# Causal self plus context cross attention, then shared and routed expert feed-forward

A Trainium2 kernel in raw Bass, and a series of changes to it. Each change is traced through the code, then its result is given.

The kernel normalizes each batch, projects it into bf16 part stacks and values, and runs attention in four groups of four heads over a causal key set and a context key set. TensorE forms scores in PSUM, VectorE takes row maxima two groups ahead, ScalarE exponentiates, and GpSimd stages values in `vaug`, masks the diagonal and adds the two attention results. Work on the previous batch (output projection, residual, second normalization, router) runs between attention steps through one shared PSUM bank. A shared-expert pass over 16 token tiles and a pass over 39 routed row tiles follow, with expert weights selected by an index loaded from `emap`. All engines and DMAs are ordered by hand-counted semaphores, many of them advanced at the start so that ring waits have one formula.

## The inputs

The reference program's inputs, by name, type and shape:

~~~text
x: float32 [4, 512, 256]
ctx_512: float32 [4, 512, 128]
g_xattn: float32 [1]
g_ffn: float32 [1]
L0_xattn_Wk: float32 [256, 256]
L0_xattn_bk: float32 [256]
L0_xattn_Wq: float32 [256, 256]
L0_xattn_bq: float32 [256]
L0_xattn_Wv: float32 [256, 256]
L0_xattn_bv: float32 [256]
L0_xattn_Wck: float32 [128, 256]
L0_xattn_bck: float32 [256]
L0_xattn_Wcq: float32 [256, 256]
L0_xattn_bcq: float32 [256]
L0_xattn_Wcv: float32 [128, 256]
L0_xattn_bcv: float32 [256]
L0_xattn_Wp: float32 [256, 256]
L0_xattn_bp: float32 [256]
L0_ffn_Wg: float32 [256, 8]
L0_ffn_Ws1: float32 [256, 512]
L0_ffn_Ws3: float32 [256, 512]
L0_ffn_Ws2: float32 [512, 256]
L0_ffn_We1: float32 [8, 256, 512]
L0_ffn_We3: float32 [8, 256, 512]
L0_ffn_We2: float32 [8, 512, 256]
~~~

## The kernel

This version passes the check below. Parts that the changes do not touch are left out, as marked.

~~~python
from contextlib import ExitStack
import concourse.bass as bass
import numpy as np
from concourse import mybir
F32 = mybir.dt.float32
BF16 = mybir.dt.bfloat16
I32 = mybir.dt.int32
ALU = mybir.AluOpType
ACT = mybir.ActivationFunctionType
AX = mybir.AxisListType.X
P = 128
BATCH, SEQ, DM, DC = 4, 512, 256, 128
HEADS, HD = 16, 16
EXPERTS, FF, TOPK = 8, 512, 2
KT = DM // P
QT = SEQ // P
TOK = BATCH * SEQ
NTILE = TOK // P
G = 4
SLOTS = 6
ROWS = HD * SLOTS
STACKED = ROWS + 2
SCALE = float(HD) ** -0.5
EPS = 1e-5
NEG = -1e30
RTILES = (TOK * TOPK + EXPERTS * (P - 1)) // P
XW = DM + 2
FT = FF // P
TR_BANK = (0, 1, 2)
MM_BANK, MM_RING = 4, 4
A_BANK = 0
B_BANK = 4
O_BANK, MISC_BANK = 6, 7
DOWN_BANK = 6
OUTPUTS = [("split", 0, 0), ("split", 0, 1), ("split", 1, 0), ("split", 1, 1), ("value", 0, 0), ("value", 0, 1),
           ("split", 2, 0), ("split", 2, 1), ("split", 3, 0), ("split", 3, 1), ("value", 1, 0), ("value", 1, 1)]
NSPLIT = sum(o[0] == "split" for o in OUTPUTS)
NVALUE = len(OUTPUTS) - NSPLIT
SPLIT_RING = 4
Q_PARTS = (0, 0, 0, 1, 1, 2)
K_PARTS = (0, 1, 2, 0, 1, 0)
def build(nc, x, ctx_in, w_proj, w_cross, w_out, part_bias, row_params, Wg, Ws1, Ws3, Ws2, We1, We3, We2, out):
    with ExitStack() as ctx:
        def sb(name, shape, dt=F32):
            return ctx.enter_context(nc.sbuf_tensor(name, shape, dt))
        def sem(name):
            return ctx.enter_context(nc.semaphore(name))
        stacks = nc.dram_tensor("stacks", [BATCH, 4, 3, HD, HEADS, SEQ], BF16).ap()
        maxrows = nc.dram_tensor("maxrows", [BATCH * G, 2, G * QT, 2, P], BF16).ap()
        shared_rows = nc.dram_tensor("shared_rows", [TOK, DM], F32).ap()
        routed_rows = nc.dram_tensor("routed_rows", [RTILES * P, XW], F32).ap()
        ps = ctx.enter_context(nc.psum_tensor("ps", [P, 8, 512], F32))
# ... lines 53 to 69 left out
        V = sb("V", [P, BATCH, 2, QT, DM])
        NW = EXPERTS + 1
# ... lines 72 to 74 left out
        def cut(words):
            at[0] += words
            assert at[0] <= w_words
            return arena[:, at[0] - words:at[0]]
        stk = cut(G * 4 * G * SEQ // 2).bitcast(BF16).rearrange("p (s t h q) -> p s t h q", s=G, t=4, h=G)
        ONE_PAIR = float(np.uint32(0x3F803F80).view(np.float32))
        stk_pairs = arena[ROWS:STACKED, 0:G * 4 * G * SEQ // 2].rearrange("p (s y t w) -> p s y t w", s=G, y=2, t=2)
        def key_ones(half):
            return stk_pairs[:, 2 * half:2 * half + 2, :, 1].rearrange("p s y w -> p (s y) w")
# ... lines 84 to 92 left out
        def cut2(words):
            at2[0] += words
            assert at2[0] <= s2_words, at2[0]
            return arena2[:, at2[0] - words:at2[0]]
# ... lines 97 to 116 left out
        Y = cut2(QT * DM).rearrange("p (t c) -> p t c", t=QT)
        YT = cut2(KT * SEQ).rearrange("p (k t) -> p k t", k=KT)
# ... lines 119 to 132 left out
        def rcut(words):
            rat[0] += words
            assert rat[0] <= BATCH * 2 * QT * DM - NTILE * XW
            return rt[:, rat[0] - words:rat[0]]
        NE = NTILE * EXPERTS
        def rcut3():
            return rcut(NE).rearrange("p (n e) -> p n e", n=NTILE)
# ... lines 140 to 155 left out
        NC_I = max(RTILES, NTILE, EXPERTS)
# ... lines 157 to 168 left out
        def ahead(name, n):
            return sem(name), n
# ... lines 171 to 188 left out
        STACK_DMAS = 16 * 4 * 3
# ... lines 190 to 221 left out
        gated_ready = sem("gated_ready")
        hid_ready, HID0 = ahead("hid_ready", 2)
        ht_done = sem("ht_done")
        hT_ready, HT0 = ahead("hT_ready", 1)
        down_done, DOWN0 = ahead("down_done", 2)
        yout_ready, YO0 = ahead("yout_ready", 2)
        row_out = sem("row_out")
        ROW0 = 32
        pool_waited = sem("pool_waited")
        dve_waited = sem("dve_waited")
        row_added = sem("row_added")
        add_turn, ADD0 = ahead("add_turn", 2)
        assert RTILES % (BATCH - 1) == 0
        PAD_TILES = RTILES // (BATCH - 1)
        routed_tiles = routed_rows.rearrange("(t p) c -> p t c", p=P)
        x_tiles = x.rearrange("(n p) c -> p n c", p=P)
        ctx_tiles = ctx_in.rearrange("(n p) c -> p n c", p=P)
        out_tiles = out.rearrange("(n p) c -> n p c", p=P)
        block = ctx.enter_context(nc.Block())
        def key_tile(v):
            y, j = (1, v) if v < QT else (0, v - QT)
            return y, j, (0 if y else P * j)
        def a_unit(k):
            y, r = (1, k) if k < 8 else (0, k - 8)
            qt, pair = r // 2, r % 2
            return y, qt, pair, (SEQ if y else P * (qt + 1))
        JOBS = [("max", 0), ("prev", "y"), ("prev", "yt0"), ("prev", "yt1"), ("prev", "z0"), ("y", 0, 1), ("prev", "z1"),
                ("max", 1), ("y", 0, 0), ("y", 1, 1),
                ("max", 2), ("y", 1, 0), ("prev", "rt0"), ("prev", "rt1"), ("prev", "logits"), ("y", 2, 1),
                ("max", 3), ("y", 2, 0), ("y", 3, 1)]
        PREV_JOBS = [j for j in JOBS if j[0] == "prev"]
        def job(b, *what):
            if isinstance(b, int) and b == BATCH:
                return len(JOBS) * BATCH - len(PREV_JOBS) + PREV_JOBS.index(what)
            n = JOBS.index(what)
            if isinstance(b, int) and b == 0:
                return 1 + [j for j in JOBS if j not in PREV_JOBS].index(what)
            if isinstance(b, int) and b == BATCH - 1 and n > JOBS.index(("max", G - 1)):
                n -= 1
            return len(JOBS) * b + n + 1 - len(PREV_JOBS)
        @block.sync
        def _(sp):
            for b in range(BATCH):
                sp.dma_start(xall[:, 4 * b:4 * b + 4, :], x_tiles[:, 4 * b:4 * b + 4, :]).then_inc(x_in[b], 16)
                if b == 0:
                    sp.dma_start(ctx_sb, ctx_tiles).then_inc(ctx_loaded, 16)
            for r in range(SPLIT_RING):
                sp.sem_inc(parts_out[r], PARTS0)
            sp.sem_inc(mrow_out, MROW0)
            sp.sem_inc(row_out, ROW0)
            per_batch = 16 * (NSPLIT // SPLIT_RING)
            def load_stack(b, g):
                for t in range(4):
                    at_slot = 0
                    for run in (((0, 0, 0), (1, 1), (2,)) if t % 2 == 0 else ((0, 1, 2), (0, 1), (0,))):
                        dst = stk[HD * at_slot:HD * (at_slot + len(run)), g, t]
# ... lines 278 to 310 left out
            with sp.Fori(0, BATCH - 1) as b:
                for g in range(G):
                    max_rows(G * b + g + 1, (g + 1) % 2, (g + 1) % G)
                    sp.wait_ge(av_done, AV0 + 8 * (G * b + g) + 8)
                    load_stack(b + 1, g)
                    if g == 1:
# ... lines 317 to 322 left out
            ro = routed_rows.rearrange("(n p) c -> n p c", p=P)
            sp.wait_ge(shared_in, 16)
            for t in range(4):
                sp.dma_start(xrow[:, t, 0:DM], sh[t]).then_inc(row_in[t], 16)
            sp.wait_ge(av_done, AV0 + 8 * G * BATCH)
            for t in range(NTILE):
                r = t % 4
                sp.wait_ge(yout_ready, YO0 + t + 1)
                sp.dma_start(out_tiles[t], yout[:, r % 2]).then_inc(row_out, 16)
                if t + 4 < NTILE:
                    sp.wait_ge(shared_in, 16 * ((t + 4) // QT + 1))
                    sp.dma_start(xrow[:, r, 0:DM], sh[t + 4]).then_inc(row_in[r], 16)
                else:
                    if r == 0:
                        sp.wait_ge(scattered, 16 * 2 * NTILE)
# ... lines 338 to 343 left out
                for r in range(4):
                    sp.wait_ge(add_turn, ADD0 + 4 * i + r + 1)
                    sp.dma_start(xrow[:, r], ro[4 * i + r + 4]).then_inc(row_in[r], 16)
            for t in range((RTILES - 4) // 4 * 4 + 4, RTILES):
                sp.wait_ge(add_turn, ADD0 + t - 4 + 1)
                sp.dma_start(xrow[:, t % 4], ro[t]).then_inc(row_in[t % 4], 16)
            sp.wait_ge(row_out, ROW0 + 16 * NTILE)
            sp.wait_ge(dummy_out, 16)
            sp.wait_ge(row_added, 16 * RTILES)
        @block.scalar
        def _(act):
            for t in range(4):
                act.dma_start(wproj[:, t], w_proj[:, t]).then_inc(proj_in[t], 16)
# ... lines 357 to 367 left out
            def copy_transposes(b, k):
                act.wait_ge(tr_done, TR0 + 3 * b + k + 1)
                dst = xnT[:, k] if k < 2 else ctxT
                act.copy(dst, ps[:, TR_BANK[k]]).then_inc(trT_ready, 1)
            def projections_batch(b, last):
                n = 0
                for i, (kind, t, half) in enumerate(OUTPUTS):
# ... lines 375 to 400 left out
            def high_rows(b, u, r, *what):
                act.wait_ge(misc_ready, MR0 + (job(b, *what) if what else 0) + 1)
                if what:
                    act.wait_ge(mrow_out, MROW0 + 16 * (u - 1))
                act.activation(mrow[:, r, 0], ps[0:32, MISC_BANK, 0:P], ACT.Copy, scale=-1.0).then_inc(mrow_high, 1)
            def exponentials(b, g, v):
                y, j, q0 = key_tile(v)
                step = 8 * (G * b + g) + v
                act.wait_ge(av_done, AV0 + step - 3)
                for h in range(G):
                    act.wait_ge(b_scores, 4 * step + h + 1)
                    act.activation(prob[:, v % 4, h, q0:SEQ], ps[:, B_BANK + h % 2, q0:SEQ], ACT.Exp,
                                   scale=SCALE).then_inc(exp_done, 1)
            def copy_o(b, g, y):
                u = G * b + g
                act.wait_ge(av_done, AV0 + 8 * u + (4 if y else 8))
                if g:
                    act.wait_ge(misc_ready, MR0 + job(b, "y", g - 1, y) + 1)
                elif not (isinstance(b, int) and b == 0):
                    act.wait_ge(misc_ready, MR0 + (job(b - 1, "y", G - 1, 1) if y else job(b, "prev", "y")) + 1)
                act.copy(osb[:, y], ps[:, O_BANK]).then_inc(o_copied, 1)
            def columns_out(b, name):
                act.wait_ge(misc_ready, MR0 + job(b, "prev", name) + 1)
                act.copy(YT[:, int(name[-1])], ps[:, MISC_BANK]).then_inc(misc_free, 1)
            def router_exp(b):
                act.wait_ge(misc_ready, MR0 + job(b, "prev", "logits") + 1)
                act.activation(expz[:, bass.ds(QT * (b - 1), QT)].rearrange("p n e -> p (n e)"),
                               ps[:, MISC_BANK, 0:QT * EXPERTS], ACT.Exp, scale=-1.0).then_inc(misc_free, 1)
            def store_rows(b):
                act.wait_ge(xr_ready, QT * b)
                act.dma_start(shared_rows.rearrange("(n p) c -> p n c", p=P)[:, bass.ds(QT * (b - 1), QT)],
                              xr[:, NTILE - QT:NTILE, 0:DM] if b is BATCH else xstage).then_inc(shared_in, 16)
            def attention_batch(b, first, last):
                for g in range(G):
                    for v in range(8):
                        exponentials(b, g, v)
                        if v == 1 and g > 0:
                            copy_o(b, g - 1, 0)
                        elif v == 1 and not first:
                            copy_o(b - 1, G - 1, 0)
                        if v == 1 and not (last and g == G - 1):
                            high_rows(b, G * b + g + 1, (g + 1) % 2, "max", g)
                        if v == 5:
                            copy_o(b, g, 1)
                        if not first and v in (3, 4) and g in (0, 2):
                            columns_out(b, ("yt" if g == 0 else "rt") + str(v - 3))
                        if not first and (g, v) == (2, 5):
                            router_exp(b)
                        if not first and (g, v) == (2, 3):
                            store_rows(b)
# ... lines 451 to 455 left out
            copy_o(BATCH - 1, G - 1, 0)
            def copy_rows(t, r):
                act.wait_ge(xt_done, t + 1)
                act.wait_ge(up_done, UP0 + 2 * t - 2)
                act.copy(xT[:, r % 2].rearrange("p k t -> p (k t)"), ps[:, 0, 0:DM]).then_inc(xT_ready, 1)
            def tanh(t, r):
                act.wait_ge(up_done, UP0 + 2 * t + 1)
                act.wait_ge(hid_ready, HID0 + t - 1)
                act.activation(th[:, r % 2], ps[:, 1 + r % 2], ACT.Tanh, scale=0.5).then_inc(tanh_done, 1)
            def copy_hidden(t, r):
                act.wait_ge(ht_done, t + 1)
                act.wait_ge(down_done, DOWN0 + t - 1)
                act.copy(hT[:, r % 2].rearrange("p f t -> p (f t)"), ps[:, 5]).then_inc(hT_ready, 1)
            def routed_out(rt, r):
                act.wait_ge(down_done, DOWN0 + NTILE + rt + 1)
                act.wait_ge(add_turn, ADD0 + rt - 1)
                act.activation(yout[:, r % 2], ps[:, DOWN_BANK, 0:DM], ACT.Copy,
                               scale=xrow[:, r, DM + 1:DM + 2]).then_inc(yout_ready, 1)
            def step(t, r, todo):
                if todo >= 3:
                    copy_rows(t + 2, r + 2)
                if todo >= 2:
                    tanh(t + 1, r + 1)
                copy_hidden(t, r)
            copy_rows(0, 0)
            copy_rows(1, 1)
            tanh(0, 0)
            for t in range(NTILE):
                step(t, t % 4, 3)
                if t == 0:
                    columns_out(BATCH, "yt0")
                    columns_out(BATCH, "yt1")
                if t == 3:
                    store_rows(BATCH)
                    columns_out(BATCH, "rt0")
                    columns_out(BATCH, "rt1")
                if t == 4:
                    router_exp(BATCH)
            act.wait_ge(row_out, ROW0 + 16 * NTILE)
            with act.Fori(0, (RTILES - 2) // 4) as i:
                for r in range(4):
                    step(NTILE + 4 * i + r, r, 3)
                    routed_out(4 * i + r, r)
            for rt in range((RTILES - 2) // 4 * 4, RTILES):
                step(NTILE + rt, rt % 4, min(3, RTILES - rt))
                routed_out(rt, rt % 4)
        @block.vector
        def _(dve):
# ... lines 504 to 509 left out
            for n in range(NTILE):
                if n % 4 == 0:
                    dve.wait_ge(x_in[n // 4], 16)
                dve.bn_stats(stats[:, n], xall[:, n]).then_inc(stats_done, 1)
                if n % 4 == 3:
                    for m in range(n - 3, n + 1):
                        dve.wait_ge(stats_done, m + 1)
                        dve.bn_aggr(mv[:, m], stats[:, m]).then_inc(aggr_done, 1)
            def low_part(b, n):
                r = n % SPLIT_RING
                dve.wait_ge(split_rest, REST0 + NSPLIT * b + n + 1)
                dve.wait_ge(split_mid, NSPLIT * b + n + 1)
                dve.tensor_tensor(parts[:, r, 2], rest[:, n % 2], parts[:, r, 1], ALU.subtract).then_inc(split_low, 1)
            def normalize_x(b):
                dve.wait_ge(rstd_step, 2 * b + 2)
                dve.wait_ge(tr_done, TR0 + 3 * b - 1)
                for t in range(4):
                    dve.tensor_scalar(xn[:, t], xall[:, 4 * b + t], mv[:, 4 * b + t, 0:1], rstd[:, bass.ds(4 * b + t, 1)],
                                      ALU.subtract, ALU.mult).then_inc(xn_ready, 1)
# ... lines 529 to 557 left out
            def unit_max(u, r, k):
                y, qt, pair, keys = a_unit(k)
                dve.wait_ge(a_scores, 16 * u + k + 1)
                slot = A_BANK + 2 * (k % 2)
                dve.tensor_reduce(maxes[:, r, y, 2 * pair:2 * pair + 2, qt], ps[:, slot:slot + 2, 0:keys], AX,
                                  ALU.max).then_inc(a_maxed, 1)
            def middle_rows(u, r):
                dve.wait_ge(mrow_high, u + 1)
                dve.scalar_tensor_tensor(out=mrow[:, r, 1], in0=ps[0:32, MISC_BANK, 0:P], scalar=-1.0, in1=mrow[:, r, 0],
                                         op0=ALU.mult, op1=ALU.subtract).then_inc(mrow_ready, 1)
                dve.wait_ge(mrow_ready, u + 1)
                dve.sem_inc(misc_free, 1)
            def normalize(u, y, number):
                dve.wait_ge(misc_ready, MR0 + number + 1)
                rows = ps[:, MISC_BANK].rearrange("p (q h c) -> p q h c", q=QT, h=G)
                done = 2 * u + (1 if y else 2)
                dve.reciprocal(recip[:, y], rows[:, :, :, HD]).then_inc(recip_done, 1)
                dve.wait_ge(recip_done, done)
                dve.wait_ge(y_added, YA0 + u)
                dve.tensor_tensor(ynorm[:, y], rows[:, :, :, 0:HD],
                                  recip[:, y].unsqueeze(3).to_broadcast([P, QT, G, HD]), ALU.mult).then_inc(ynorm_ready, 1)
                dve.wait_ge(ynorm_ready, done)
                dve.sem_inc(misc_free, 1)
            def residual(b, half):
                dve.wait_ge(misc_ready, MR0 + job(b, "prev", f"z{half}") + 1)
                dve.wait_ge(xb_ready, b)
                tiles = xall[:, bass.ds(QT * (b - 1) + 2 * half, 2)]
                dve.scalar_tensor_tensor(out=tiles, in0=ps[:, MISC_BANK].rearrange("p (t c) -> p t c", t=2),
                                         scalar=tanh_g[:, 0:1], in1=tiles, op0=ALU.mult, op1=ALU.add).then_inc(misc_free, 1)
            def second_stats(b):
                dve.wait_ge(misc_free, MISC0 + job(b, "prev", "z1") + 1)
                dve.sem_inc(dve_waited, 1)
                for t in range(QT):
                    dve.bn_stats(stats[:, t], xall[:, QT * (b - 1) + t]).then_inc(stats2_done, 1)
                for t in range(QT):
                    dve.wait_ge(stats2_done, QT * (b - 1) + t + 1)
                    dve.sem_inc(dve_waited, 1)
                    dve.bn_aggr(mv[:, t], stats[:, t]).then_inc(aggr2_done, 1)
            def second_rows(b, half):
                dve.wait_ge(v_staged, G * b)
                dve.wait_ge(rstd2_step, 2 * b)
                for t in range(2 * half, 2 * half + 2):
                    n = QT * (b - 1) + t
                    dve.tensor_scalar(xr[:, n, 0:DM] if b is BATCH else xstage[:, t], xall[:, n], mv[:, t, 0:1],
                                      rstd[:, t:t + 1], ALU.subtract, ALU.mult).then_inc(xr_ready, 1)
            def attention_batch(b, first, last):
                for g in range(G):
                    for v in range(8):
                        if not (last and g >= 2):
                            unit_max(G * b + g + 2, g % 2, 2 * v)
                            unit_max(G * b + g + 2, g % 2, 2 * v + 1)
                        if v == 1 and not (last and g == G - 1):
                            middle_rows(G * b + g + 1, (g + 1) % 2)
                        if v == 2 and g > 0:
                            normalize(G * b + g - 1, 0, job(b, "y", g - 1, 0))
                        elif v == 2 and not first:
                            normalize(G * b - 1, 0, job(b, "prev", "y"))
                        if v == 6:
                            normalize(G * b + g, 1, job(b, "y", g, 1))
                        if not first and g == 0 and v in (5, 7):
                            residual(b, (v - 5) // 2)
                        if not first and (g, v) == (1, 3):
                            second_stats(b)
                        if not first and g == 2 and v < 2:
                            second_rows(b, v)
# ... lines 623 to 633 left out
            def chain(ins):
                steps_done[0] += 1
                ins.then_inc(route_step, 1)
                dve.wait_ge(route_step, steps_done[0])
            def over_e(t):
                return t.unsqueeze(2).to_broadcast([P, NTILE, EXPERTS])
# ... lines 640 to 688 left out
            def hidden(t, r):
                a, b_ = ps[:, 1 + r % 2], ps[:, 3 + r % 2]
                dve.wait_ge(tanh_done, t + 1)
                dve.scalar_tensor_tensor(out=gated[:, r % 2], in0=th[:, r % 2], scalar=1.0, in1=a, op0=ALU.add,
                                         op1=ALU.mult).then_inc(gated_ready, 1)
                dve.wait_ge(gated_ready, t + 1)
                dve.wait_ge(up_done, UP0 + 2 * t + 2)
                dve.tensor_tensor(hid[:, r % 2], gated[:, r % 2], b_, ALU.mult).then_inc(hid_ready, 1)
            def shared_out(t, r):
                dve.wait_ge(down_done, DOWN0 + t + 1)
                dve.wait_ge(row_out, ROW0 + 16 * (t - 1))
                dve.scalar_tensor_tensor(out=yout[:, r % 2], in0=ps[:, DOWN_BANK, 0:DM], scalar=ffn_c[:, 0:1],
                                         in1=xall[:, t], op0=ALU.mult, op1=ALU.add).then_inc(yout_ready, 1)
            hidden(0, 0)
            for t in range(NTILE):
                hidden(t + 1, t + 1)
                if t == 1:
# ... lines 706 to 723 left out
        def _(pool):
# ... lines 725 to 743 left out
            def alone():
                pool.sem_inc(pool_waited, 1)
# ... lines 746 to 756 left out
            with pool.Fori(0, BATCH) as b:
                pool.wait_ge(tr_done, TR0 + 3 * b)
                pool.tensor_copy(ctx_b, ctx_sb[:, bass.ds(4 * b, 4)]).then_inc(ctx_staged, 1)
                for n in range(NSPLIT):
                    pool.wait_ge(split_rest, REST0 + NSPLIT * b + n + 1)
                    alone()
                    pool.tensor_scalar(parts[:, n % SPLIT_RING, 1], rest[:, n % 2], 1.0, None,
                                       ALU.mult).then_inc(split_mid, 1)
            pool.wait_ge(mm_done, MM0 + BATCH * len(OUTPUTS))
            pool.memset(vaug, 0.0).then_inc(vaug_clear, 1)
            pool.wait_ge(vaug_clear, 1)
            pool.memset(vaug[:, :, :, :, HD:HD + 1], 1.0).then_inc(vaug_clear, 1)
            pool.wait_ge(vaug_clear, 2)
            pool.wait_ge(value_ready, VAL0 + BATCH * NVALUE)
            pool.wait_ge(tbp_ready, 1)
            def add_types(b, g):
                u = G * b + g
                pool.wait_ge(ynorm_ready, 2 * u + 2)
                if g == 0 and not (isinstance(b, int) and b == 0):
                    pool.wait_ge(misc_ready, MR0 + job(b, "prev", "yt1") + 1)
                cols = Y[:, :, G * HD * g:G * HD * (g + 1)].rearrange("p q (h d) -> p q h d", h=G)
                pool.tensor_tensor(cols, ynorm[:, 0], ynorm[:, 1], ALU.add).then_inc(y_added, 1)
            def second_rstd(b):
                pool.wait_ge(aggr2_done, QT * b)
                alone()
                r_b = rstd[:, 0:QT]
                pool.tensor_tensor(r_b, mv[:, 0:QT, 1], eps_c[:].to_broadcast([P, QT]),
                                   ALU.add).then_inc(rstd2_step, 1)
                pool.wait_ge(rstd2_step, 2 * b - 1)
                alone()
                pool.tensor_tensor(r_b, r_b, minus_half[:].to_broadcast([P, QT]), ALU.pow).then_inc(rstd2_step, 1)
            def attention_batch(b, first):
                for g in range(G):
                    u = G * b + g
                    pool.wait_ge(av_done, AV0 + 8 * u - 8)
                    pool.tensor_copy(vaug[:, g % 2, :, :, 0:HD], V[:, b, :, :, G * HD * g:G * HD * (g + 1)].rearrange(
                        "p y j (h d) -> p (y j) h d", h=G)).then_inc(v_staged, 1)
                    if g > 0:
                        add_types(b, g - 1)
                    elif not first:
                        add_types(b - 1, G - 1)
                    if g == 1:
                        tiles = xall[:, bass.ds(4 * b, 4)]
                        pool.tensor_tensor(tiles, tiles, tbp[:].unsqueeze(1).to_broadcast([P, 4, DM]),
                                           ALU.add).then_inc(xb_ready, 1)
                    for v in range(4, 8):
                        _y, j, q0 = key_tile(v)
                        pool.wait_ge(exp_done, EXP0 + 4 * (8 * u + v) + 4)
                        alone()
                        diag = prob[:, v % 4, :, q0:q0 + P]
                        pool.affine_select(out=diag, in_=diag, compare_op=ALU.is_ge, fill=0.0, base=0,
                                           pattern=[[0, G], [1, P]], channel_multiplier=-1).then_inc(masked, 1)
                    if g == 1 and not first:
                        second_rstd(b)
                    if g == 2 and not first:
                        pool.wait_ge(xr_ready, QT * b)
                        pool.wait_ge(shared_in, 16 * b)
                        pool.tensor_copy(xr[:, bass.ds(QT * (b - 1), QT), 0:DM], xstage).then_inc(xr_kept, 1)
            attention_batch(0, True)
            with pool.Fori(1, BATCH - 1) as b:
                attention_batch(b, False)
            attention_batch(BATCH - 1, False)
            add_types(BATCH - 1, G - 1)
            pool.iota(consts_i, pattern=[[1, NC_I]], base=0, channel_multiplier=0).then_inc(route_const, 1)
            pool.iota(tok_i, pattern=[[P, NTILE]], base=0, channel_multiplier=1).then_inc(route_const, 1)
            pool.wait_ge(route_const, 2)
            pool.tensor_scalar(order_e, consts_i[:, 0:EXPERTS], -1.0, float(EXPERTS), ALU.mult, ALU.add).then_inc(row_tail, 1)
            pool.tensor_scalar(steps, consts_i[:, 0:NTILE], float(P), None, ALU.mult).then_inc(row_tail, 1)
            pool.tensor_scalar(tile_no, consts_i[:, 0:RTILES], 1.0, None, ALU.mult).then_inc(row_tail, 1)
            pool.memset(ones_e, 1.0).then_inc(row_tail, 1)
            pool.memset(restart, 1.0).then_inc(row_tail, 1)
# ... lines 828 to 830 left out
            pool.wait_ge(slots_ready, 1)
            pool.wait_ge(xr_ready, NTILE)
            pool.wait_ge(xr_kept, BATCH - 1)
            pool.wait_ge(pad_out, 16 * (BATCH - 1))
            pool.tensor_copy(xr[:, :, DM].bitcast(I32), tok_i).then_inc(row_tail, 1)
            for k in range(2):
                pool.wait_ge(slots_ready, k + 1)
                if k:
                    pool.wait_ge(scattered, 16 * NTILE)
                pool.tensor_copy(xr[:, :, DM + 1], wts[:, k]).then_inc(row_tail, 1)
                pool.wait_ge(row_tail, 7 + k)
                for n in range(NTILE):
                    pool.indirect_dma_start(out=routed_rows[:, :], out_offset=bass.IndirectOffsetOnAxis(
                        ap=slot_i[:, k, n:n + 1].bitcast(mybir.dt.uint32), axis=0), in_=xr[:, n, :], in_offset=None).then_inc(scattered, 16)
            pool.wait_ge(row_out, ROW0 + 16 * NTILE)
            pool.wait_ge(dummy_out, 16)
            def add_rows(rt, r):
                pool.wait_ge(yout_ready, YO0 + NTILE + rt + 1)
                alone()
                pool.indirect_dma_start(out=out[:, :], out_offset=bass.IndirectOffsetOnAxis(
                    ap=xrow[:, r, DM:DM + 1].bitcast(mybir.dt.uint32), axis=0), in_=yout[:, r % 2], in_offset=None,
                    compute_op=ALU.add).then_inc(row_added, 16)
                pool.wait_ge(row_added, 16 * (rt + 1))
                pool.sem_inc(add_turn, 1)
            with pool.Fori(0, RTILES // 4) as i:
# ... lines 856 to 860 left out
        def _(pe):
# ... lines 862 to 865 left out
            def to_columns(b, k):
                pe.wait_ge(trT_ready, TRT0 + 3 * b + k - 2)
                src = xn if k < 2 else ctx_b
                for t in range(QT):
                    mm = pe.transpose(ps[:, TR_BANK[k], P * t:P * t + P], src[:, t, P * (k % 2):P * (k % 2) + P], ident[:])
                mm.then_inc(tr_done, 1)
            WEIGHT_ORDER = [("split", 0), ("split", 1), ("split", 2), ("value", 0), ("split", 3)]
            SPLITS = [i for i, o in enumerate(OUTPUTS) if o[0] == "split"]
            VALUES = [i for i, o in enumerate(OUTPUTS) if o[0] == "value"]
            def x_to_columns(b):
                pe.wait_ge(xn_ready, 4 * b + 4)
                to_columns(b, 0)
                to_columns(b, 1)
# ... lines 879 to 916 left out
            pe.wait_ge(late_in, 32)
            def score_unit(u, b, g, k):
                y, qt, pair, keys = a_unit(k)
                pe.wait_ge(a_maxed, AMAX0 + 16 * u + k - 1)
                slot = A_BANK + 2 * (k % 2)
                for s in range(2):
                    h = 2 * pair + s
                    mm = pe.matmul(ps[:, slot + s, 0:keys], stk[0:ROWS, g, 2 * y, h, P * qt:P * qt + P],
                                   stk[0:ROWS, g, 2 * y + 1, h, 0:keys], start=True, stop=bool(y))
                    if not y:
                        mm = pe.matmul(ps[:, slot + s, keys - P:keys], ident_b[:], causal_b[:], start=False, stop=True)
                mm.then_inc(a_scores, 1)
            def key_scores(b, g, v, heads):
                y, j, q0 = key_tile(v)
                for h in heads:
                    pe.wait_ge(exp_done, EXP0 + 4 * (8 * (G * b + g) + v) + h - 1)
                    pe.matmul(ps[:, B_BANK + h % 2, q0:SEQ], stk[0:STACKED, g, 2 * y + 1, h, P * j:P * j + P],
                              stk[0:STACKED, g, 2 * y, h, q0:SEQ], start=True, stop=True).then_inc(b_scores, 1)
            def times_values(b, g, v):
                y, j, q0 = key_tile(v)
                u = G * b + g
                if v == 0:
                    pe.wait_ge(v_staged, u + 1)
                if j == 0:
                    pe.wait_ge(o_copied, OC0 + 2 * u + (0 if y else 1))
                pe.wait_ge(exp_done, EXP0 + 4 * (8 * u + v) + 4)
                if not y:
                    pe.wait_ge(masked, 4 * u + j + 1)
                for h in range(G):
                    mm = pe.matmul(ps[32 * h:32 * h + 32, O_BANK, q0:SEQ], vaug[:, g % 2, v, h], prob[:, v % 4, h, q0:SEQ],
                                   start=j == 0, stop=j == QT - 1)
                mm.then_inc(av_done, 1)
            def max_to_rows(u, r, wait_job):
                pe.wait_ge(a_maxed, AMAX0 + 16 * u + 16)
                pe.wait_ge(misc_free, MISC0 + wait_job)
                pe.transpose(ps[0:32, MISC_BANK, 0:P], maxes[:, r].rearrange("p y h q -> p (y h q)"),
                             ident[:]).then_inc(misc_ready, 1)
            def o_to_rows(u, y, number):
                pe.wait_ge(o_copied, OC0 + 2 * u + (1 if y else 2))
                pe.wait_ge(misc_free, MISC0 + number)
                for t in range(QT):
                    mm = pe.transpose(ps[:, MISC_BANK, P * t:P * t + P], osb[:, y, P * t:P * t + P], ident[:])
                mm.then_inc(misc_ready, 1)
            def y_to_columns(b, k):
                pe.wait_ge(y_added, YA0 + G * b)
                pe.wait_ge(misc_free, MISC0 + job(b, "prev", f"yt{k}"))
                for t in range(QT):
                    mm = pe.transpose(ps[:, MISC_BANK, P * t:P * t + P], Y[:, t, P * k:P * k + P], ident[:])
                mm.then_inc(misc_ready, 1)
# ... lines 966 to 973 left out
            def normed_to_columns(b, k):
                pe.wait_ge(xr_ready, QT * b)
                pe.wait_ge(misc_free, MISC0 + job(b, "prev", f"rt{k}"))
                for t in range(QT):
                    rows = (xr[:, NTILE - QT + t] if b is BATCH else xstage[:, t])[:, P * k:P * k + P]
                    mm = pe.transpose(ps[:, MISC_BANK, P * t:P * t + P], rows, ident[:])
                mm.then_inc(misc_ready, 1)
# ... lines 981 to 987 left out
            def attention_batch(b, first, last):
                for g in range(G):
                    ahead_g, ahead_b = (g + 2) % G, b + (g + 2) // G
                    pe.wait_ge(stack_in[g], STACK_DMAS * (b + 1))
                    pe.wait_ge(max_in[g], 32 * (b + 1))
                    if not (last and g >= 2):
                        pe.wait_ge(stack_in[ahead_g], STACK_DMAS * (ahead_b + 1))
                    for v in range(8):
                        key_scores(b, g, v, (0, 1))
                        if v >= 2:
                            times_values(b, g, v - 2)
                        elif g > 0:
                            times_values(b, g - 1, 6 + v)
                        elif not first:
                            times_values(b - 1, G - 1, 6 + v)
                        key_scores(b, g, v, (2, 3))
                        if not (last and g >= 2):
                            score_unit(G * b + g + 2, ahead_b, ahead_g, 2 * v)
                            score_unit(G * b + g + 2, ahead_b, ahead_g, 2 * v + 1)
                        if v == 1 and not (last and g == G - 1):
                            max_to_rows(G * b + g + 1, (g + 1) % 2, job(b, "max", g))
                        if v == 2 and g > 0:
                            o_to_rows(G * b + g - 1, 0, job(b, "y", g - 1, 0))
                        elif v == 2 and not first:
                            o_to_rows(G * b - 1, 0, job(b, "prev", "y"))
                        if v == 6:
                            o_to_rows(G * b + g, 1, job(b, "y", g, 1))
                        if not first and g == 0:
                            if v in (3, 4):
                                y_to_columns(b, v - 3)
                            if v in (5, 7):
                                project_out(b, (v - 5) // 2)
                        if not first and g == 2:
                            if v in (3, 4):
                                normed_to_columns(b, v - 3)
                            if v == 5:
                                router(b)
# ... lines 1025 to 1037 left out
            o_to_rows(G * BATCH - 1, 0, job(BATCH, "prev", "y"))
            def rows_to_columns(t, r, turn):
                pe.wait_ge(row_in[r], 16 * turn)
                pe.wait_ge(xT_ready, XT0 + t)
                for k in range(KT):
                    mm = pe.transpose(ps[:, 0, P * k:P * k + P], xrow[:, r, P * k:P * k + P], ident[:])
                mm.then_inc(xt_done, 1)
            def up(t, r, e, turn_hidden=None):
                pe.wait_ge(xT_ready, XT0 + t + 1)
                pe.wait_ge(hid_ready, HID0 + t - 1)
                for m in range(2):
                    if m and turn_hidden:
                        turn_hidden()
                    for k in range(KT):
                        mm = pe.matmul(ps[:, 1 + 2 * m + r % 2], xT[:, r % 2, k], w13[:, e, m, k], start=k == 0, stop=k == KT - 1)
                    mm.then_inc(up_done, 1)
            def hidden_to_columns(t, r):
                pe.wait_ge(hid_ready, HID0 + t + 1)
                pe.wait_ge(hT_ready, HT0 + t)
                for f in range(FT):
                    mm = pe.transpose(ps[:, 5, P * f:P * f + P], hid[:, r % 2, P * f:P * f + P], ident[:])
                mm.then_inc(ht_done, 1)
            def down(t, r, e):
                pe.wait_ge(hT_ready, HT0 + t + 1)
                pe.wait_ge(yout_ready, YO0 + t)
                for f in range(FT):
                    mm = pe.matmul(ps[:, DOWN_BANK, 0:DM], hT[:, r % 2, f], w2[:, e, f], start=f == 0, stop=f == FT - 1)
                mm.then_inc(down_done, 1)
            pe.wait_ge(shared_w_in, 16 * 3)
            rows_to_columns(0, 0, 1)
            rows_to_columns(1, 1, 1)
            up(0, 0, EXPERTS)
            for t in range(NTILE):
                rows_to_columns(t + 2, (t + 2) % 4, (t + 2) // 4 + 1)
                if t + 1 < NTILE:
                    up(t + 1, t + 1, EXPERTS, lambda: hidden_to_columns(t, t))
                else:
                    pe.wait_ge(emap_ready, 1)
                    pe.wait_ge(expert_w_in, 16 * 3 * EXPERTS)
                    first = pe.value_load(emap[0:1, 0:1], min_val=0, max_val=EXPERTS - 1)
                    up(t + 1, t + 1, first, lambda: hidden_to_columns(t, t))
                if t == 0:
                    y_to_columns(BATCH, 0)
                if t == 1:
                    project_out(BATCH, 0)
                if t == 3:
                    normed_to_columns(BATCH, 0)
                if t == 4:
# ... lines 1086 to 1093 left out
                if t == 5:
                    pe.wait_ge(chosen_ready, 1)
                    flat = chosen_b.rearrange("p e n -> p (e n)")
                    pe.matmul(ps[:, MISC_BANK, 0:NE], before_b[:], flat, start=True, stop=True)
                    pe.matmul(ps[:, MISC_BANK, NE:2 * NE], ones_b[:], flat, start=True, stop=True).then_inc(counts_done, 1)
            turns = NTILE // 4
            def expert(rt):
                return pe.value_load(emap[0:1, bass.ds(rt, 1)], min_val=0, max_val=EXPERTS - 1)
            with pe.Fori(0, (RTILES - 2) // 4) as i:
                for r in range(4):
                    rt = 4 * i + r
                    rows_to_columns(NTILE + rt + 2, (r + 2) % 4, turns + i + 1 + (r + 2) // 4)
                    up(NTILE + rt + 1, r + 1, expert(rt + 1), lambda: hidden_to_columns(NTILE + rt, r))
                    down(NTILE + rt, r, expert(rt))
            for rt in range((RTILES - 2) // 4 * 4, RTILES):
                if rt + 2 < RTILES:
                    rows_to_columns(NTILE + rt + 2, (rt + 2) % 4, turns + (rt + 2) // 4 + 1)
                if rt + 1 < RTILES:
                    up(NTILE + rt + 1, rt + 1, expert(rt + 1), lambda: hidden_to_columns(NTILE + rt, rt))
                else:
                    hidden_to_columns(NTILE + rt, rt)
                down(NTILE + rt, rt, expert(rt))
def _layout(inputs):
    import numpy as np
    a = {name: np.asarray(v) for name, v in inputs.items()}
    def attn(name):
        return a["L0_xattn_" + name]
    def by_dim(w):
        return w.reshape(w.shape[:-1] + (HEADS, HD)).swapaxes(-1, -2).reshape(w.shape)
    def rows(w):
        return w.reshape(-1, P, w.shape[-1]).transpose(1, 0, 2)
    arrays = {
        "x": a["x"].reshape(TOK, DM),
        "ctx": a["ctx_512"].reshape(TOK, DC),
        "w_proj": np.stack([rows(by_dim(attn("Wq"))), rows(by_dim(attn("Wk"))), rows(by_dim(attn("Wcq"))),
                            rows(attn("Wv"))], 1),
        "w_cross": np.stack([by_dim(attn("Wck")), attn("Wcv")], 1),
        "w_out": rows(attn("Wp")),
        "part_bias": np.stack([by_dim(attn(n)).reshape(KT, P).T for n in ("bq", "bk", "bcq", "bck")], 1),
        "row_params": np.concatenate([attn("bv"), attn("bcv"), attn("bp"), a["g_xattn"], a["g_ffn"]]),
    }
    for name in ("Wg", "Ws1", "Ws3", "Ws2", "We1", "We3", "We2"):
        arrays[name] = a["L0_ffn_" + name]
    return {name: np.ascontiguousarray(v) for name, v in arrays.items()}
def kernel(**inputs):
# ... lines 1139 to 1143 left out
    for name, a in _layout(inputs).items():
        arrays[f"in_{name}"] = a
        args.append(nc.dram_tensor(f"in_{name}", a.shape, mybir.dt.from_np(a.dtype), kind="ExternalInput").ap())
    args.append(nc.dram_tensor("out_0", (TOK + P, DM), F32, kind="ExternalOutput").ap())
# ... lines 1148 to 1151 left out
~~~

## The check

Each version is built for the chip and then run in the instruction-level simulator with its race detector on. The run must end, and the outputs must be finite and agree with the reference within bounds. A version can fail by a data race (a PSUM bank conflict among them), a semaphore race, a deadlock, NaN or inf, wrong values, a read of memory that it has not written, or a refusal by the build. The simulator fills memory that was never written with NaN and refuses most reads of bytes that still belong to an earlier tile.

## Change 1, to the kernel above

This one passes the check and is taken as given; a later change starts from it.

~~~diff
--- before.py
+++ after.py
@@ -241,6 +241,10 @@
         def key_tile(v):
             y, j = (1, v) if v < QT else (0, v - QT)
             return y, j, (0 if y else P * j)
+        def b_bank(b, g, h):
+            if isinstance(b, int) and b == BATCH - 1 and g >= 2:
+                return (B_BANK + h if h < 2 else A_BANK + h - 2), 4
+            return B_BANK + h % 2, 2
         def a_unit(k):
             y, r = (1, k) if k < 8 else (0, k - 8)
             qt, pair = r // 2, r % 2
~~~

## Change 2, on top of change 1

~~~diff
--- before.py
+++ after.py
@@ -413,7 +413,7 @@
                 act.wait_ge(av_done, AV0 + step - 3)
                 for h in range(G):
                     act.wait_ge(b_scores, 4 * step + h + 1)
-                    act.activation(prob[:, v % 4, h, q0:SEQ], ps[:, B_BANK + h % 2, q0:SEQ], ACT.Exp,
+                    act.activation(prob[:, v % 4, h, q0:SEQ], ps[:, b_bank(b, g, h)[0], q0:SEQ], ACT.Exp,
                                    scale=SCALE).then_inc(exp_done, 1)
             def copy_o(b, g, y):
                 u = G * b + g
@@ -476,11 +476,11 @@
                 act.activation(yout[:, r % 2], ps[:, DOWN_BANK, 0:DM], ACT.Copy,
                                scale=xrow[:, r, DM + 1:DM + 2]).then_inc(yout_ready, 1)
             def step(t, r, todo):
-                if todo >= 3:
-                    copy_rows(t + 2, r + 2)
                 if todo >= 2:
                     tanh(t + 1, r + 1)
                 copy_hidden(t, r)
+                if todo >= 3:
+                    copy_rows(t + 2, r + 2)
             copy_rows(0, 0)
             copy_rows(1, 1)
             tanh(0, 0)
@@ -930,12 +930,12 @@
                     if not y:
                         mm = pe.matmul(ps[:, slot + s, keys - P:keys], ident_b[:], causal_b[:], start=False, stop=True)
                 mm.then_inc(a_scores, 1)
-            def key_scores(b, g, v, heads):
+            def key_scores(b, g, v, h):
                 y, j, q0 = key_tile(v)
-                for h in heads:
-                    pe.wait_ge(exp_done, EXP0 + 4 * (8 * (G * b + g) + v) + h - 1)
-                    pe.matmul(ps[:, B_BANK + h % 2, q0:SEQ], stk[0:STACKED, g, 2 * y + 1, h, P * j:P * j + P],
-                              stk[0:STACKED, g, 2 * y, h, q0:SEQ], start=True, stop=True).then_inc(b_scores, 1)
+                bank, ring = b_bank(b, g, h)
+                pe.wait_ge(exp_done, EXP0 + 4 * (8 * (G * b + g) + v) + h + 1 - ring)
+                pe.matmul(ps[:, bank, q0:SEQ], stk[0:STACKED, g, 2 * y + 1, h, P * j:P * j + P],
+                          stk[0:STACKED, g, 2 * y, h, q0:SEQ], start=True, stop=True).then_inc(b_scores, 1)
             def times_values(b, g, v):
                 y, j, q0 = key_tile(v)
                 u = G * b + g
@@ -996,18 +996,23 @@
                     pe.wait_ge(max_in[g], 32 * (b + 1))
                     if not (last and g >= 2):
                         pe.wait_ge(stack_in[ahead_g], STACK_DMAS * (ahead_b + 1))
+                    else:
+                        pe.wait_ge(a_maxed, AMAX0 + 16 * G * BATCH)
                     for v in range(8):
-                        key_scores(b, g, v, (0, 1))
+                        key_scores(b, g, v, 0)
+                        if not (last and g >= 2):
+                            score_unit(G * b + g + 2, ahead_b, ahead_g, 2 * v)
+                        key_scores(b, g, v, 1)
                         if v >= 2:
                             times_values(b, g, v - 2)
                         elif g > 0:
                             times_values(b, g - 1, 6 + v)
                         elif not first:
                             times_values(b - 1, G - 1, 6 + v)
-                        key_scores(b, g, v, (2, 3))
+                        key_scores(b, g, v, 2)
                         if not (last and g >= 2):
-                            score_unit(G * b + g + 2, ahead_b, ahead_g, 2 * v)
                             score_unit(G * b + g + 2, ahead_b, ahead_g, 2 * v + 1)
+                        key_scores(b, g, v, 3)
                         if v == 1 and not (last and g == G - 1):
                             max_to_rows(G * b + g + 1, (g + 1) % 2, job(b, "max", g))
                         if v == 2 and g > 0:
@@ -1072,7 +1077,6 @@
             rows_to_columns(1, 1, 1)
             up(0, 0, EXPERTS)
             for t in range(NTILE):
-                rows_to_columns(t + 2, (t + 2) % 4, (t + 2) // 4 + 1)
                 if t + 1 < NTILE:
                     up(t + 1, t + 1, EXPERTS, lambda: hidden_to_columns(t, t))
                 else:
@@ -1080,6 +1084,7 @@
                     pe.wait_ge(expert_w_in, 16 * 3 * EXPERTS)
                     first = pe.value_load(emap[0:1, 0:1], min_val=0, max_val=EXPERTS - 1)
                     up(t + 1, t + 1, first, lambda: hidden_to_columns(t, t))
+                rows_to_columns(t + 2, (t + 2) % 4, (t + 2) // 4 + 1)
                 if t == 0:
                     y_to_columns(BATCH, 0)
                 if t == 1:
@@ -1104,18 +1109,21 @@
             def expert(rt):
                 return pe.value_load(emap[0:1, bass.ds(rt, 1)], min_val=0, max_val=EXPERTS - 1)
             with pe.Fori(0, (RTILES - 2) // 4) as i:
+                this = expert(4 * i)
                 for r in range(4):
                     rt = 4 * i + r
+                    after = expert(rt + 1)
+                    up(NTILE + rt + 1, r + 1, after, lambda: hidden_to_columns(NTILE + rt, r))
                     rows_to_columns(NTILE + rt + 2, (r + 2) % 4, turns + i + 1 + (r + 2) // 4)
-                    up(NTILE + rt + 1, r + 1, expert(rt + 1), lambda: hidden_to_columns(NTILE + rt, r))
-                    down(NTILE + rt, r, expert(rt))
+                    down(NTILE + rt, r, this)
+                    this = after
             for rt in range((RTILES - 2) // 4 * 4, RTILES):
-                if rt + 2 < RTILES:
-                    rows_to_columns(NTILE + rt + 2, (rt + 2) % 4, turns + (rt + 2) // 4 + 1)
                 if rt + 1 < RTILES:
                     up(NTILE + rt + 1, rt + 1, expert(rt + 1), lambda: hidden_to_columns(NTILE + rt, rt))
                 else:
                     hidden_to_columns(NTILE + rt, rt)
+                if rt + 2 < RTILES:
+                    rows_to_columns(NTILE + rt + 2, (rt + 2) % 4, turns + (rt + 2) // 4 + 1)
                 down(NTILE + rt, rt, expert(rt))
 def _layout(inputs):
     import numpy as np
~~~

The change takes score banks from `b_bank`, with a ring of four late in the last batch, interleaves `score_unit` with `key_scores`, and reorders the feed-forward steps. Two things are to be checked: whether each `key_scores` write follows the `exponentials` read of its bank's previous scores, including where the ring length changes, and whether `rows_to_columns`, `up` and `copy_rows` wait on one another without a cycle.

`times_values` waits for `EXP0 + 4 * (8 * u + v) + 4` before using a step's four heads, so `EXP0 + n` means n finished exponentials. Number the steps 8 * (G * b + g) + v. Step 111 closes group 1 of batch 3 with ring 2, and its head 2, exponential 447, is read from bank `B_BANK + h % 2`, which is 4.

Step 112 opens group 2. Its head 0 gets bank 4 again but ring 4, so the PE waits for 448 + 0 + 1 - 4 = 445 exponentials. Its preceding score wait, for head 3 of step 111, asked for 446, and the added `a_maxed` wait counts VectorE reductions. Nothing there covers number 447. Head 1 repeats the fault on bank 5, asking for 446 where 448 are needed, but is issued later.

In the feed-forward part, `up(t + 1)` and `rows_to_columns(t + 2)` need `copy_rows(t + 1)` from the preceding `step`, and `copy_rows(t + 2)` needs `rows_to_columns(t + 2)` and `up(t)`; no cycle forms. The break is the ring change: the PE writes bank 4 while ScalarE may still read it.

Verdict: it fails with a data race.

Result: the version failed with a data race.

~~~text
PsumBankConflict: PSUM bank conflict (core 0): PE WRITE(ps) and the earlier Activation READ(ps) both use PSUM bank 4, partitions 0-31, and nothing orders them: the earlier instruction is Activation instruction #589 and engine PE is only synchronized with Activation instructions through #588. Two engines may not access one 2048-byte PSUM bank within the same 32-partition quadrant at the same time, reads included and whether or not their bytes overlap (here partitions 0-127 on Activation and 0-127 on PE): the bank is one single-ported RAM per partition and the hardware does not arbitrate. On trn2 the NEFF runs to completion and NRT reports TRAINIUM_NC_ERROR_TYPE_PSUM_COLLISION (NRT_EXEC_COMPLETED_WITH_ERR, code 1004), a colliding read can return corrupted data and a colliding Activation or DVE write is mostly dropped; measured for every pairing of a PE write, an Activation read or write and a DVE read or write in one block, clean across quadrants and across banks. Order the two with a semaphore wait, or put them on different banks. (neuron-cc's scheduler fences such pairs, in a pass concourse does not run; Tile serializes the accesses to each PSUM bank.)
[cut]
~~~

## Change 3, to the kernel above

~~~diff
--- before.py
+++ after.py
@@ -598,8 +598,8 @@
                 dve.wait_ge(rstd2_step, 2 * b)
                 for t in range(2 * half, 2 * half + 2):
                     n = QT * (b - 1) + t
-                    dve.tensor_scalar(xr[:, n, 0:DM] if b is BATCH else xstage[:, t], xall[:, n], mv[:, t, 0:1],
-                                      rstd[:, t:t + 1], ALU.subtract, ALU.mult).then_inc(xr_ready, 1)
+                    dve.tensor_scalar(xr[:, n, 0:DM] if b is BATCH else xstage[:, t], xall[:, n], mv[:, n, 0:1],
+                                      rstd[:, bass.ds(n, 1)], ALU.subtract, ALU.mult).then_inc(xr_ready, 1)
             def attention_batch(b, first, last):
                 for g in range(G):
                     for v in range(8):
~~~

The change makes `second_rows` take its mean from `mv` and its scale from `rstd` at column `n` instead of column `t`. Two things are to be checked: whether column `n` holds what `second_stats` and `second_rstd` computed for that tile in every batch, and whether `mv[:, n, 0:1]` and `bass.ds(n, 1)` are valid operands for both a loop-valued `b` and `BATCH`.

`second_stats` ends in `dve.bn_aggr(mv[:, t], stats[:, t])` with `t` from 0 to 3 for every batch, and `second_rstd` works on `r_b = rstd[:, 0:QT]`. The second normalization's figures therefore live in columns 0 to 3 only. `n = QT * (b - 1) + t` gives 0 to 3 for `b` 1, but 4 to 7, 8 to 11 and 12 to 15 for `b` 2, 3 and `BATCH`. Those `mv` columns were filled at the start by `dve.bn_aggr(mv[:, m], stats[:, m])` from the loaded `x`, and `normalize_x` uses them and the same `rstd` columns for the first normalization. Since then `residual` and the `tbp` addition have changed `xall`, so these means and scales belong to another tensor.

The operands themselves are legal. `xall[:, n]` already takes the same index, `normalize_x` uses the forms `mv[:, 4 * b + t, 0:1]` and `bass.ds(4 * b + t, 1)`, and 15 is within both buffers. So nothing stops the build or the run, and three of the four token batches carry wrongly normalized rows into the experts and the output.

Verdict: it gives wrong values.

Result: the version gave wrong values.

~~~text
output 0 (4, 512, 256): relative error 2.286e-01 (under 2e-2 is asked for); farthest at (3, 2, 18): -37.718414306640625 for -20.225143432617188
~~~

## Change 4, to the kernel above

~~~diff
--- before.py
+++ after.py
@@ -785,20 +785,29 @@
                 pool.wait_ge(rstd2_step, 2 * b - 1)
                 alone()
                 pool.tensor_tensor(r_b, r_b, minus_half[:].to_broadcast([P, QT]), ALU.pow).then_inc(rstd2_step, 1)
-            def attention_batch(b, first):
+            def stage_values(b, g):
+                pool.wait_ge(av_done, AV0 + 8 * (G * b + g) - 8)
+                pool.tensor_copy(vaug[:, g % 2, :, :, 0:HD], V[:, b, :, :, G * HD * g:G * HD * (g + 1)].rearrange(
+                    "p y j (h d) -> p (y j) h d", h=G)).then_inc(v_staged, 1)
+            def attention_batch(b, first, last):
                 for g in range(G):
                     u = G * b + g
-                    pool.wait_ge(av_done, AV0 + 8 * u - 8)
-                    pool.tensor_copy(vaug[:, g % 2, :, :, 0:HD], V[:, b, :, :, G * HD * g:G * HD * (g + 1)].rearrange(
-                        "p y j (h d) -> p (y j) h d", h=G)).then_inc(v_staged, 1)
                     if g > 0:
                         add_types(b, g - 1)
                     elif not first:
                         add_types(b - 1, G - 1)
                     if g == 1:
+                        if first:
+                            pool.wait_ge(tbp_ready, 1)
                         tiles = xall[:, bass.ds(4 * b, 4)]
                         pool.tensor_tensor(tiles, tiles, tbp[:].unsqueeze(1).to_broadcast([P, 4, DM]),
                                            ALU.add).then_inc(xb_ready, 1)
+                    if not (last and g == G - 1):
+                        stage_values(b + (g + 1) // G, (g + 1) % G)
+                    if g == 3 and not first:
+                        pool.wait_ge(xr_ready, QT * b)
+                        pool.wait_ge(shared_in, 16 * b)
+                        pool.tensor_copy(xr[:, bass.ds(QT * (b - 1), QT), 0:DM], xstage).then_inc(xr_kept, 1)
                     for v in range(4, 8):
                         _y, j, q0 = key_tile(v)
                         pool.wait_ge(exp_done, EXP0 + 4 * (8 * u + v) + 4)
@@ -808,14 +817,11 @@
                                            pattern=[[0, G], [1, P]], channel_multiplier=-1).then_inc(masked, 1)
                     if g == 1 and not first:
                         second_rstd(b)
-                    if g == 2 and not first:
-                        pool.wait_ge(xr_ready, QT * b)
-                        pool.wait_ge(shared_in, 16 * b)
-                        pool.tensor_copy(xr[:, bass.ds(QT * (b - 1), QT), 0:DM], xstage).then_inc(xr_kept, 1)
-            attention_batch(0, True)
+            stage_values(0, 0)
+            attention_batch(0, True, False)
             with pool.Fori(1, BATCH - 1) as b:
-                attention_batch(b, False)
-            attention_batch(BATCH - 1, False)
+                attention_batch(b, False, False)
+            attention_batch(BATCH - 1, False, True)
             add_types(BATCH - 1, G - 1)
             pool.iota(consts_i, pattern=[[1, NC_I]], base=0, channel_multiplier=0).then_inc(route_const, 1)
             pool.iota(tok_i, pattern=[[P, NTILE]], base=0, channel_multiplier=1).then_inc(route_const, 1)
~~~

The change stages `vaug` one group ahead through `stage_values`, after `add_types`, and moves the copy of `xstage` into `xr` to group 3, before the masks. Two things are to be checked: whether the `av_done` wait covers the last read of the `vaug` half being overwritten, and whether the copy finishes before the next batch's `second_rows` writes `xstage`.

The pass for unit u = 4b + g now stages unit w = u + 1 into half `(g + 1) % 2`, last read by `times_values` of unit w - 2. Each unit adds eight to `av_done`, one per `times_values` call, on that call's last head's matmul; the Trainium skill's page "TensorE: Matmul & The Clock Gate" states that matmuls complete in program order. Units 0 to w - 2 make 8w - 8, exactly the wait in `stage_values`. Unit u - 1's products need masks and staging issued in earlier passes, so no circle closes. One staging before the passes and fifteen within them reach the 16 that `v_staged` must hold.

`second_rows(b + 1, ...)` waits for `v_staged` 4(b + 1), now reached in pass 2 of batch b, before the copy. It also waits for `rstd2_step` 2(b + 1), posted by the `ALU.pow` of `second_rstd(b + 1)`, issued after the copy. The "GPSIMD Engine Reference" page states that each core finishes its share before starting the next instruction and that completion needs all eight cores. The `pow` count therefore follows the copy on every core, and `xstage` is read before it is overwritten.

Verdict: it passes the check.

Result: the version passed the check.
